# A change to a kernel

A Trainium2 kernel in raw Bass. Each change is traced through the code before it is run; then its result is given, and at the end why.

## The inputs

From the reference program:

~~~python
kernel_name = 'mk_xattn_seq_d4_seqx_r2_4c1af9'
~~~

The reference program's inputs, by name, type and shape:

~~~text
x: float32 [8, 512, 512]
ctx_2048: float32 [8, 512, 1024]
mask_S_fk1: float32 [512]
mask_S_fk0: float32 [512]
L0_xattn_Wq: float32 [512, 1024]
L0_xattn_Wk: float32 [1024, 1024]
L0_xattn_Wv: float32 [1024, 1024]
L0_xattn_Wo: float32 [1024, 512]
L0_xattn_bo: float32 [512]
L0_xattn_token_indices_A: int32 [2]
L0_xattn_token_indices_B: int32 [2]
L1_xattn_wq: float32 [512, 512]
L1_xattn_wk: float32 [1024, 128]
L1_xattn_wv: float32 [1024, 128]
L1_xattn_wo: float32 [512, 512]
L1_xattn_norm_w: float32 [512]
L2_xattn_wq: float32 [512, 512]
L2_xattn_wk: float32 [1024, 128]
L2_xattn_wv: float32 [1024, 128]
L2_xattn_wo: float32 [512, 512]
L2_xattn_norm_w: float32 [512]
L3_xattn_wq: float32 [512, 512]
L3_xattn_wk: float32 [1024, 128]
L3_xattn_wv: float32 [1024, 128]
L3_xattn_wo: float32 [512, 512]
L3_xattn_norm_w: float32 [512]
~~~

## The kernel

This version passes the check below. Parts that the changes do not touch are left out, as marked.

~~~python
from contextlib import ExitStack, contextmanager
import concourse.bass as bass
from concourse import mybir
P = 128
W = 512
F32 = mybir.dt.float32
F32R = mybir.dt.float32r
I32 = mybir.dt.int32
ALU = mybir.AluOpType
ACT = mybir.ActivationFunctionType
AX = mybir.AxisListType
B = 8
C = 512
CT = 1024
S = 512
# ... lines 16 to 19 left out
PROJ = INNER0 + LAYERS * KV
KT = S // P
QT = S // P
CK = C // P
EPS = 1e-5
SUPPRESS = 20.0
DMA = 16
SHIFT = 96
# ... lines 28 to 34 stand in the diff
    KB = PROJ // P
    VP = 3
    VB = KT * VP
    PAIRS = B // 2
    CHUNK_AT = {2 * j + 1: j for j in range(NCH)}
    FIRST_AT = {(0, 2 * i): i for i in range(len(first))}
    RAW = 3
# ... lines 42 to 47 stand in the diff
        def sem(n):
            return mem.enter_context(nc.semaphore(f"{name}_{n}"))
        w_hi = sb("w_hi", [P, KC, PROJ], F32R)
        w_lo = sb("w_lo", [P, KC, PROJ], F32R)
        c_hi = [sb(f"c_hi{i}", [P, KC, S], F32R) for i in range(2)]
# ... lines 53 to 59 stand in the diff
        c_rounded = sem("c_rounded")
# ... lines 61 to 66 stand in the diff
        k_taken = sem("k_taken")
        v_taken = sem("v_taken")
        k_stored = [sem(f"k_stored{i}") for i in range(2)]
        v_stored = [sem(f"v_stored{i}") for i in range(2)]
# ... lines 71 to 81 left out
        def w_place(n):
            if n < EARLY:
                return start_place("w", n)
# ... lines 85 to 90 stand in the diff
            body(0, False)
            with eng.Fori(1, PAIRS - 1) as bb:
                body(bb, False)
            body(PAIRS - 1, True)
        def weights_behind(bb, par, n, last):
            if isinstance(bb, int) and bb == 0 and par == 0 and 0 <= n < KB - EARLY:
                return EARLY + n
            return KB + n if last and par == 1 and n >= 0 else None
# ... lines 99 to 106 stand in the diff
                slot, count = w_place(n)
                src = (wk if n < KB else wv).rearrange("(k p) n -> p k n", p=P)
                sp.dma_start(raw[slot].rearrange("p (k n) -> p k n", k=KC), columns(src, n % KB))                    .then_inc(raw_in[slot], DMA)
            def load_c(b, place, j):
                slot, count = c_place(place, j)
                src = ctx_t[b].rearrange("(k p) s -> p k s", p=P)
                sp.dma_start(raw[slot].rearrange("p (k s) -> p k s", k=2), pair(src, j)).then_inc(raw_in[slot], DMA)
# ... lines 114 to 125 left out
            def keys(bb, last):
                for par in range(2):
# ... lines 128 to 134 stand in the diff
                            load_c_behind(0 if last and par == 1 else b + 1, b + 1, CHUNK_AT[n])
                        w = weights_behind(bb, par, n, last)
# ... lines 137 to 139 left out
            def values(bb, last):
                for par in range(2):
# ... lines 142 to 152 stand in the diff
                            sp.wait_ge(f_split if i else w_split, i if i else 2 * KB)
# ... lines 154 to 160 stand in the diff
        @block.scalar
        def _(act):
            def round_w(n):
                slot, count = w_place(n)
                act.wait_ge(raw_in[slot], count * DMA)
                act.activation(columns(w_hi, n % KB), raw[slot].rearrange("p (k n) -> p k n", k=KC), ACT.Copy)                    .then_inc(w_rounded, 1)
# ... lines 167 to 175 left out
            def keys(bb, last):
                for par in range(2):
                    b = bb * 2 + par
                    for n in range(KB):
# ... lines 180 to 186 stand in the diff
                        if n in CHUNK_AT:
                            round_c(b + 1, 1 - par, CHUNK_AT[n])
            def values(bb, last):
                for par in range(2):
                    b = bb * 2 + par
                    for n in range(VB):
# ... lines 193 to 199 stand in the diff
                            i = FIRST_AT[par, n - 1]
                            slot, count = f_place(i)
                            src, hi, lo = first[i]
                            act.wait_ge(raw_in[slot], count * DMA)
                            act.activation(hi, raw[slot].rearrange("p (k s) -> p k s", k=hi.shape[1]), ACT.Copy)                                .then_inc(f_rounded, 1)
# ... lines 205 to 210 left out
        def _(dve):
# ... lines 212 to 226 left out
            def keys(bb, last):
                for par in range(2):
                    b = bb * 2 + par
# ... lines 230 to 236 stand in the diff
                            rest_w(w)
                        if n in CHUNK_AT:
                            rest_c(b + 1, 1 - par, CHUNK_AT[n])
            def values(bb, last):
                for par in range(2):
                    b = bb * 2 + par
                    for n in range(VB):
                        if n in CHUNK_AT and not (last and par == 1):
                            rest_c(B + b + 1, 1 - par, CHUNK_AT[n])
                        if last and (par, n - 1) in FIRST_AT:
                            i = FIRST_AT[par, n - 1]
                            slot, count = f_place(i)
                            src, hi, lo = first[i]
# ... lines 250 to 276 stand in the diff
                for par in range(2):
# ... lines 278 to 299 stand in the diff
        self.layers = layers
        self.d = head
        self.T = inner // P
        self.H = P // head
        self.shared = shared_kv
        self.PASS = 4 * head // P
        self.NS = self.H // 2 * KT
        self.M = self.H * QT
        self.KHEADS = 1 if shared_kv else self.H
        assert self.M == 2 * self.NS and self.T % RING == 0
RING = 4
AHEAD = 3
def attention_layers(nc, name, kind, x_in, x_out, k_scratch, v_scratch, wq, wo, shared, norm_w=None,
                     bias=None):
    L, d, T, H, NS, M, PASS = kind.layers, kind.d, kind.T, kind.H, kind.NS, kind.M, kind.PASS
    N = L * B
    has_norm = norm_w is not None
    scale = d ** -0.5
    UT = T // RING
# ... lines 319 to 325 stand in the diff
    XT = CK if has_norm else CK // 2
    XC = CK // XT
    SQ = CK
    MS = 1 + PARTS
    EARLIER = 1 if has_norm else 0
    LOAD_AT = 2 if has_norm else 0
    RS = 4 if kind.shared else 1
    RES = 4 if kind.shared else 2
    UR = CK // RES
    with ExitStack() as mem:
        def sb(n, shape, dt):
            return mem.enter_context(nc.sbuf_tensor(f"{name}_{n}", shape, dt))
        def sem(n):
            return mem.enter_context(nc.semaphore(f"{name}_{n}"))
        wq_hi, wq_lo = (w[:, :, 0:T * P] for w in shared["wq"])
# ... lines 341 to 348 stand in the diff
        a_lo = sb("a_lo", [P, T, S], F32R)
        q_ops = sb("q_ops", [P, RING, H, PASS, S], F32R)
        k_ops = sb("k_ops", [P, RING, kind.KHEADS, PASS, S], F32R)
        v = sb("v", [P, KT, P], F32)
        probs = sb("probs", [P, NS, 2, S], F32)
        sums = sb("sums", [P, H // 2, 2, S], F32) if has_norm else probs[:, 0:H // 2]
        stage = sb("stage", [P, 2, S], F32)
# ... lines 356 to 359 left out
        if has_norm:
            w_raw = sb("w_raw", [P, 1, 4 * W], F32)
            qf = sb("qf", [P, S], F32)
            inv = sb("inv", [P, S], F32)
            sq = sb("sq", [P, CK, S], F32)
            ms = sb("ms", [P, 2, S], F32)
            nw = sb("nw", [P, CK], F32)
# ... lines 367 to 380 stand in the diff
        MAXB = 5 * (4, 7, 5) + (4,) if has_norm else (4, 5, 4, 5, 7, 4, 5, 4)
        SUMB = OUTB
        OB = (4, 5, 2, 3)
# ... lines 384 to 391 stand in the diff
        w_rounded = sem("w_rounded")
        w_split = sem("w_split")
        x_in_s = sem("x_in")
        x_hi_done = sem("x_hi_done")
        x_split = sem("x_split")
# ... lines 397 to 401 left out
        q_taken = sem("q_taken")
        q_hi = sem("q_hi")
# ... lines 404 to 422 left out
        res_in = [sem(f"res_in{i}") for i in range(RS)]
        added = sem("added")
# ... lines 425 to 430 stand in the diff
            return 0 if kind.shared else h
# ... lines 432 to 435 left out
        WCH = 2 * T * P * CK // (4 * W)
        HALF = WCH // 2
        def chunk(w, c):
            src = w.rearrange("(k p) n -> p k n", p=P)
            n = src.shape[1] // HALF
            return src[:, (c % HALF) * n:(c % HALF + 1) * n, :]
        def raw_chunk(c, slot):
            n = (CK if c < HALF else T) // HALF
            return w_raw[:, slot, :].rearrange("p (k n) -> p k n", k=n), range((c % HALF) * n, (c % HALF + 1) * n)
        block = mem.enter_context(nc.Block())
        X0 = P - d
        @block.sync
        def _(sp):
            def load_k(it, t, n=None):
                s = t % RING
                b, l = (0, 0) if n is None else (n % B, n // B)
                for i, part in enumerate((0, 1, 0)):
                    at = (i * d) % P
                    dst = as_f32(k_ops[at:at + d, s, :, (i * d) // P, :])
                    if kind.shared:
                        src = k_scratch[b, INNER0 // P + l, part][t * d:(t + 1) * d, :]
                        src = src.rearrange("(h p) s -> p h s", h=1)
                    else:
                        src = k_scratch[b, t, part].rearrange("(h p) s -> p h s", h=H)
                    sp.dma_start(dst, src).then_inc(k_in[s], DMA)
            def load_q(it, t):
                s = t % RING
                sp.wait_ge(q_lo, it * T + t + 1)
                for h in range(H):
                    for i, part in enumerate((qn_lo, qn_hi, qn_hi)):
                        at = (i * d) % P
                        sp.dma_start(as_f32(q_ops[at:at + d, s, h, (i * d) // P, :]),
                                     as_f32(part[h * d:(h + 1) * d, :])).then_inc(q_in[s], DMA)
            def load_v(t, n=None):
                b, l = (0, 0) if n is None else (n % B, n // B)
                src = v_scratch[b].rearrange("k p n -> p k n")
                if kind.shared:
# ... lines 473 to 510 stand in the diff
            load_v(0)
# ... lines 512 to 518 stand in the diff
            for t in range(AHEAD):
                load_q(0, t)
            with sp.Fori(0, N) as it:
                nxt = (it + 1) % N
                for t in range(T):
                    sp.wait_ge(scored, 1 + (it * T + t) * NS)
                    it_q, t_q = place(it, t + AHEAD)
                    load_k(it_q, t_q, it if t + AHEAD < T else nxt)
                    if t == LOAD_AT:
# ... lines 528 to 534 stand in the diff
                            sp.dma_start(w_raw[:, 0, :].rearrange("p (k n) -> p k n", k=CK),
                                         chunk(wq[nxt // B], 0)).then_inc(w_in[0], DMA)
                            sp.dma_start(nw[:, :], norm_w[nxt // B]).then_inc(nw_in, DMA)
                    if t == LOAD_AT and has_norm:
                        with sp.If(it % B == B - 1):
# ... lines 540 to 554 stand in the diff
                        sp.wait_ge(pv, 1 + (it * T + t + 1) * KT)
                        load_v((t + 1) % T, it if t + 1 < T else nxt)
# ... lines 557 to 561 left out
                for o in range(CK):
                    sp.wait_ge(added, CK + it * CK + o + 1)
                    sp.dma_start(x_out[it % B][o * P:(o + 1) * P, :], results[:, o % RES, :])\
                        .then_inc(stored[o % RES], DMA)
                    if o + RS < CK:
                        sp.dma_start(x_res[:, (o + RS) % RS, :],
                                     x_in[it % B][(o + RS) * P:(o + RS + 1) * P, :])\
                            .then_inc(res_in[(o + RS) % RS], DMA)
# ... lines 570 to 576 stand in the diff
            for t in range(AHEAD):
                sp.wait_ge(k_in[t], ring_count(N, t) * (3 * DMA))
                sp.wait_ge(q_in[t], ring_count(N, t) * (3 * H * DMA))
            sp.wait_ge(v_in, (N + 1 if kind.shared else N * T + 1) * DMA)
        @block.gpsimd
        def _(pool):
            for credit in (scored, pv, normed, *([den_taken] if has_norm else []), *stored):
# ... lines 584 to 590 stand in the diff
            pool.wait_ge(consts, 1)
# ... lines 592 to 600 stand in the diff
                    pool.tensor_tensor(sq[:, 0, :], sq[:, 0, :], sq[:, k, :], ALU.add).then_inc(sq_step, 1)
# ... lines 602 to 637 left out
        def _(act):
            def round_chunk(c, slot, count, l=0):
# ... lines 640 to 643 left out
                for i, k in enumerate(ks):
                    if c < HALF and has_norm:
                        ins = act.activation(wq_hi[:, k, :], raw[:, i, :], ACT.Copy, scale=nw[:, k:k + 1])
                    else:
# ... lines 648 to 662 stand in the diff
                    act.wait_ge(q_proj, it * T + t + 1)
                if not first:
                    it_p, t_p = (it, t - 1) if t > 0 else (it - 1, T - 1)
                    act.wait_ge(q_in[t_p % RING], ring_count(it_p, t_p) * (3 * H * DMA))
# ... lines 667 to 673 stand in the diff
                    ins = act.activation(q_ops[SHIFT:SHIFT + 1, t % RING, h, PASS - 1, :],
                                         ps[32 * h:32 * h + 1, TURNB, :], ACT.Copy)
                ins.then_inc(shifted, 1)
# ... lines 677 to 681 left out
            def round_output(it, t):
                act.wait_ge(normed, 1 + it * T + t + 1)
                act.activation(a_hi[:, t, :], stage[:, t % 2, :], ACT.Copy).then_inc(o_hi, 1)
            if has_norm:
                round_x(0, 0)
                squares(0)
# ... lines 688 to 694 stand in the diff
                act.wait_ge(w_split, HALF)
# ... lines 696 to 698 left out
            with act.Fori(0, N) as it:
                for t in range(T):
                    for s in range(NS):
# ... lines 702 to 709 stand in the diff
                            act.wait_ge(q_taken, (it + 1) * T)
# ... lines 711 to 728 left out
            if has_norm:
                round_q(N, AHEAD - 1)
        @block.vector
        def _(dve):
# ... lines 733 to 763 stand in the diff
                hi, lo = (wq_hi, wq_lo) if c < HALF else (wo_hi, wo_lo)
                for i, k in enumerate(ks):
                    if c < HALF and has_norm:
                        ins = dve.scalar_tensor_tensor(out=lo[:, k, :], in0=raw[:, i, :], scalar=nw[:, k:k + 1],
# ... lines 768 to 770 left out
                ins.then_inc(w_split, 1)
            def mean_square(n):
                dve.wait_ge(ssum_done, n + 1)
                dve.tensor_scalar(ms[:, 0, :], bank(SUMB), 1.0 / C, EPS, ALU.mult, ALU.add).then_inc(ms_step, 1)
            def invert_mean_square(n, i):
                w = S // PARTS
# ... lines 777 to 792 stand in the diff
                col = n % QT + 32 * (n // QT)
                dve.tensor_reduce(max_cols[:, col:col + 1], bank(MAXB[n]),
# ... lines 795 to 801 stand in the diff
                for i in parts:
# ... lines 803 to 813 left out
            def normalise(it, t):
                dve.wait_ge(recip_done, (it * T + t + 1) * PARTS)
                dve.tensor_tensor(stage[:, t % 2, :], bank(OUTB), stage[:, t % 2, :], ALU.mult).then_inc(normed, 1)
            if has_norm:
                split_x(0, 0)
                rest_chunk(0, 0, 1)
                mean_square(0)
# ... lines 821 to 830 stand in the diff
                if has_norm:
# ... lines 832 to 858 left out
                for o in range(CK):
# ... lines 860 to 868 left out
                    ins.then_inc(added, 1)
        @block.tensor
        def _(pe):
            bank_q = q_taken if has_norm else q_lo
# ... lines 873 to 879 stand in the diff
                        pe.wait_ge(w_split, 2 * (it // B) + 1)
                for k in tiles:
# ... lines 882 to 888 stand in the diff
            def maxima(it, t, n):
                s = t % RING
                if n == 0:
                    pe.wait_ge(k_in[s], ring_count(it, t) * (3 * DMA))
                    pe.wait_ge(q_in[s], ring_count(it, t) * (3 * H * DMA))
# ... lines 894 to 930 left out
            def denominators(it, t):
# ... lines 932 to 941 left out
                last.then_inc(den_done, 1)
            def project_out(o, tiles):
                for t in tiles:
                    for i, (w, a) in enumerate(((wo_hi, a_hi), (wo_hi, a_lo), (wo_lo, a_hi))):
                        last = pe.matmul(bank(OB[o]), w[:, t, o * P:(o + 1) * P], a[:, t, :],
# ... lines 947 to 966 stand in the diff
                for t in range(T):
                    for n in range(H // 2):
                        if t == 0 and n == 1:
                            pe.wait_ge(added, CK + it * CK)
# ... lines 971 to 1022 left out
                for o in range(2, CK):
# ... lines 1024 to 1031 stand in the diff
        shared = dict(wq=halves("wq", [P, CK, INNER0]), x=halves("x", [P, CK, S]))
        x_rows = a["x_t"][0].rearrange("(k p) s -> p k s", p=P)
# ... lines 1034 to 1040 stand in the diff
                         a["wq"], a["wo"], shared, norm_w=a["norm_w"])
def kernel(**inputs):
# ... lines 1043 to 1070 left out
~~~

## The check

Each version is built for the chip and then run in the instruction-level simulator with its race detector on. The run must end, and the outputs must be finite and agree with the reference within bounds. A version can fail by a data race, a semaphore race, a deadlock, NaN or inf, wrong values, a read of memory that it has not written, or a refusal by the build. The simulator fills memory that was never written with NaN and refuses most reads of bytes that still belong to an earlier tile. The race detector takes semaphore waits and drains, with what follows from them, as order. Queue order serves between TensorE's matmuls and transposes, except in the row-tile case below; on another engine it does not order a compute instruction's write after an earlier compute instruction's read, whatever the distance. It also counts as data races, when nothing orders them, two engines on one PSUM bank and 32-partition quadrant, reads included; two matmuls from different row tiles of one tiling mode into one bank and quadrant; and two Pool instructions in which different Q7 cores both read or both write the same 16 partitions, the cores being counted from each operand's start partition. A wait on an engine's compute instruction covers its earlier compute instructions. Most reads of SBUF or PSUM bytes last written under another tensor's name are refused, padding included.

## Change 1, to the kernel above

~~~diff
--- before.py
+++ after.py
@@ -28,7 +28,7 @@
 BIAS = 64
 def as_f32(ap):
     return ap.bitcast(F32)
-def project_contexts(nc, ctx_t, wk, wv, k_scratch, v_scratch, first):
+def project_contexts(nc, ctx_t, wk, wv, k_scratch, v_scratch, first, bias, bias_rows):
     name = "cp"
     KC = CT // P
     NCH = KC // 2
@@ -42,6 +42,8 @@
     START = [("c", 0), ("w", 0), *(("c", j) for j in range(1, NCH)), *(("w", n) for n in range(1, 5))]
     EARLY = 5
     LAST_RAW = RAW - 1
+    BANKS = 4
+    V_BANK = 2 * KB * PAIRS % BANKS
     with ExitStack() as mem:
         def sb(n, shape, dt):
             return mem.enter_context(nc.sbuf_tensor(f"{name}_{n}", shape, dt))
@@ -53,7 +55,19 @@
         c_lo = [sb(f"c_lo{i}", [P, KC, S], F32R) for i in range(2)]
         raw = [sb(f"raw{i}", [P, 2 * S], F32) for i in range(RAW)]
         out = [sb(f"out{i}", [P, 2, W], F32R) for i in range(2)]
-        ps = mem.enter_context(nc.psum_tensor(f"{name}_ps", [P, 2, W], F32))
+        PER = S // P
+        masks = sb("masks", [P, 2, PER], F32)
+        amount = sb("amount", [P, 2, PER], F32)
+        b_hi = sb("b_hi", [P, 2, PER], F32R)
+        b_lo = sb("b_lo", [P, 2, PER], F32R)
+        ind = sb("ind", [P, 2, PER], F32R)
+        key_i = sb("key_i", [P, PER], I32)
+        key = sb("key", [P, PER], F32)
+        tok_i = sb("tok_i", [P, 4], I32)
+        tok = sb("tok", [P, 4], F32)
+        tok_w = sb("tok_w", [P, 4], F32)
+        hit = sb("hit", [P, 4, PER], F32)
+        ps = mem.enter_context(nc.psum_tensor(f"{name}_ps", [P, BANKS, W], F32))
         raw_in = [sem(f"raw_in{i}") for i in range(RAW)]
         w_rounded = sem("w_rounded")
         w_split = sem("w_split")
@@ -61,6 +75,11 @@
         c_split = sem("c_split")
         f_rounded = sem("f_rounded")
         f_split = sem("f_split")
+        key_made = sem("key_made")
+        bias_in = sem("bias_in")
+        bias_step = sem("bias_step")
+        bias_made = sem("bias_made")
+        bias_out = sem("bias_out")
         k_done = sem("k_done")
         v_done = sem("v_done")
         k_hi = sem("k_hi")
@@ -85,6 +104,8 @@
             return LAST_RAW, len(START) // RAW + n - EARLY + 1
         def f_place(i):
             return LAST_RAW, len(START) // RAW + 2 * KB - EARLY + i + 1
+        def v_bank(n):
+            return (n + V_BANK) % BANKS
         def width(n):
             return W if n % VP < 2 else LAYERS * KV
         def pairs(eng, body):
@@ -99,8 +120,9 @@
         block = mem.enter_context(nc.Block())
         @block.gpsimd
         def _(pool):
-            for credit in (k_taken, v_taken, *k_stored, *v_stored):
+            for credit in (*k_stored, *v_stored):
                 pool.sem_inc(credit, 1)
+            pool.iota(key_i[:, :], pattern=[[1, PER]], base=0, channel_multiplier=PER).then_inc(key_made, 1)
         @block.sync
         def _(sp):
             def load_w(n):
@@ -128,7 +150,7 @@
                     b = bb * 2 + par
                     for n in range(KB):
                         m = par * KB + n
-                        sp.wait_ge(k_taken, 1 + b * KB + n + 1)
+                        sp.wait_ge(k_taken, b * KB + n + 1)
                         sp.dma_start(k_scratch[b, n].rearrange("c p s -> p c s"), as_f32(out[m % 2][:, :, :]))\
                             .then_inc(k_stored[m % 2], DMA)
                         if n in CHUNK_AT:
@@ -142,11 +164,16 @@
                     b = bb * 2 + par
                     for n in range(VB):
                         w = width(n)
-                        sp.wait_ge(v_taken, 1 + b * VB + n + 1)
+                        sp.wait_ge(v_taken, b * VB + n + 1)
                         sp.dma_start(v_scratch[b, n // VP][:, (n % VP) * W:(n % VP) * W + w],
                                      as_f32(out[n % 2][:, 0, 0:w])).then_inc(v_stored[n % 2], DMA)
                         if n in CHUNK_AT and not (last and par == 1):
                             load_c_behind(b + 1, B + b + 1, CHUNK_AT[n])
+                        if last and par == 1 and n == 0:
+                            sp.wait_ge(bias_made, 4)
+                            for i, rows in enumerate((b_hi, b_lo, ind)):
+                                sp.dma_start(bias_rows[2 * i:2 * i + 2].rearrange("r (p j) -> p r j", p=P),
+                                             as_f32(rows[:, :, :])).then_inc(bias_out, DMA)
                         if last and (par, n) in FIRST_AT:
                             i = FIRST_AT[par, n]
                             slot, count = f_place(i)
@@ -154,7 +181,13 @@
                             src, hi, lo = first[i]
                             sp.dma_start(raw[slot].rearrange("p (k s) -> p k s", k=hi.shape[1]), src)                                .then_inc(raw_in[slot], DMA)
             pairs(sp, keys)
+            for i, m in enumerate(("mask_a", "mask_b")):
+                sp.dma_start(masks[:, i, :], bias[m].rearrange("(p j) -> p j", p=P)).then_inc(bias_in, DMA)
+            for i, m in enumerate(("tok_a", "tok_b")):
+                sp.dma_start(tok_i[:, 2 * i:2 * i + 2], bias[m].rearrange("(a s) -> a s", a=1).broadcast_to((P, 2)))\
+                    .then_inc(bias_in, DMA)
             pairs(sp, values)
+            sp.wait_ge(bias_out, 3 * DMA)
             for i in range(2):
                 sp.wait_ge(k_stored[i], 1 + DMA * KB * PAIRS)
                 sp.wait_ge(v_stored[i], 1 + DMA * VB * PAIRS)
@@ -180,7 +213,7 @@
                         m = par * KB + n
                         act.wait_ge(k_done, b * KB + n + 1)
                         act.wait_ge(k_stored[m % 2], 1 + bb * (DMA * KB) + DMA * (m // 2))
-                        act.activation(out[m % 2][:, 0, :], ps[:, m % 2, :], ACT.Copy).then_inc(k_hi, 1)
+                        act.activation(out[m % 2][:, 0, :], ps[:, m % BANKS, :], ACT.Copy).then_inc(k_hi, 1)
                         w = weights_behind(bb, par, n - 1, last)
                         if w is not None:
                             round_w(w)
@@ -193,7 +226,7 @@
                         w = width(n)
                         act.wait_ge(v_done, b * VB + n + 1)
                         act.wait_ge(v_stored[n % 2], 1 + bb * (DMA * VB) + DMA * ((par * VB + n) // 2))
-                        act.activation(as_f32(out[n % 2][:, 0, 0:w]), ps[:, n % 2, 0:w], ACT.Copy).then_inc(v_taken, 1)
+                        act.activation(as_f32(out[n % 2][:, 0, 0:w]), ps[:, v_bank(n), 0:w], ACT.Copy).then_inc(v_taken, 1)
                         if n in CHUNK_AT and not (last and par == 1):
                             round_c(B + b + 1, 1 - par, CHUNK_AT[n])
                         if last and (par, n - 1) in FIRST_AT:
@@ -230,7 +263,7 @@
                     for n in range(KB):
                         m = par * KB + n
                         dve.wait_ge(k_hi, b * KB + n + 1)
-                        dve.tensor_tensor(out[m % 2][:, 1, :], ps[:, m % 2, :], as_f32(out[m % 2][:, 0, :]),
+                        dve.tensor_tensor(out[m % 2][:, 1, :], ps[:, m % BANKS, :], as_f32(out[m % 2][:, 0, :]),
                                           ALU.subtract).then_inc(k_taken, 1)
                         w = weights_behind(bb, par, n - 1, last)
                         if w is not None:
@@ -250,27 +283,53 @@
                             dve.wait_ge(f_rounded, i + 1)
                             dve.tensor_tensor(lo, raw[slot].rearrange("p (k s) -> p k s", k=hi.shape[1]), as_f32(hi),
                                               ALU.subtract).then_inc(f_split, 1)
+            def make_bias():
+                dve.wait_ge(bias_in, 4 * DMA)
+                dve.wait_ge(key_made, 1)
+                step = [0]
+                def then(ins):
+                    step[0] += 1
+                    ins.then_inc(bias_step, 1)
+                    dve.wait_ge(bias_step, step[0])
+                then(dve.tensor_scalar(amount[:, :, :], masks[:, :, :], -1.0, 1.0, ALU.mult, ALU.add))
+                then(dve.tensor_scalar(masks[:, :, :], amount[:, :, :], -SUPPRESS, None, ALU.mult))
+                dve.tensor_copy(b_hi[:, :, :], masks[:, :, :]).then_inc(bias_made, 1)
+                dve.wait_ge(bias_made, 1)
+                dve.tensor_tensor(b_lo[:, :, :], masks[:, :, :], as_f32(b_hi[:, :, :]), ALU.subtract)\
+                    .then_inc(bias_made, 1)
+                then(dve.tensor_copy(tok[:, :], tok_i[:, :]))
+                then(dve.tensor_scalar(tok_w[:, :], tok[:, :], 0.0, float(S), ALU.is_lt, ALU.mult))
+                then(dve.tensor_tensor(tok[:, :], tok[:, :], tok_w[:, :], ALU.add))
+                then(dve.tensor_copy(key[:, :], key_i[:, :]))
+                for i in range(4):
+                    then(dve.tensor_scalar(hit[:, i, :], key[:, :], tok[:, i:i + 1], None, ALU.is_equal))
+                then(dve.tensor_tensor(hit[:, 0, :], hit[:, 0, :], hit[:, 1, :], ALU.max))
+                then(dve.tensor_tensor(hit[:, 2, :], hit[:, 2, :], hit[:, 3, :], ALU.max))
+                then(dve.tensor_scalar(hit[:, 1, :], hit[:, 2, :], -1.0, 1.0, ALU.mult, ALU.add))
+                dve.tensor_tensor(ind[:, 0, :], hit[:, 0, :], hit[:, 1, :], ALU.mult).then_inc(bias_made, 1)
+                dve.tensor_copy(ind[:, 1, :], hit[:, 2, :]).then_inc(bias_made, 1)
             pairs(dve, keys)
             rest_w(2 * KB - 1)
+            make_bias()
             pairs(dve, values)
         @block.tensor
         def _(pe):
+            def behind(taken, at, distance):
+                if not isinstance(at, int) or at >= distance:
+                    pe.wait_ge(taken, at - distance + 1)
             def keys(bb, last):
                 for par in range(2):
                     b = bb * 2 + par
                     for n in range(KB):
                         m = par * KB + n
-                        if par == 0 and n < 2:
-                            pe.wait_ge(k_taken, 1 + b * KB)
-                        else:
-                            pe.wait_ge(k_taken, 1 + b * KB + n - 1)
+                        behind(k_taken, b * KB + n, 2 if m < 2 else BANKS)
                         for k in range(KC):
                             if n == 0 and k % 2 == 0:
                                 pe.wait_ge(c_split, b * NCH + k // 2 + 1)
                             if k == 0:
                                 pe.wait_ge(w_split, n + 1)
                             for i, (w, c) in enumerate(((w_hi, c_hi), (w_hi, c_lo), (w_lo, c_hi))):
-                                done = pe.matmul(ps[:, m % 2, :], w[:, k, n * P:(n + 1) * P], c[par][:, k, :],
+                                done = pe.matmul(ps[:, m % BANKS, :], w[:, k, n * P:(n + 1) * P], c[par][:, k, :],
                                                  start=(k == 0 and i == 0), stop=(k == KC - 1 and i == 2))
                         done.then_inc(k_done, 1)
             def values(bb, last):
@@ -278,22 +337,21 @@
                     b = bb * 2 + par
                     for n in range(VB):
                         w, t, c0 = width(n), n // VP, (n % VP) * W
-                        if par == 0 and n < 2:
-                            pe.wait_ge(v_taken, 1 + b * VB)
+                        if isinstance(b, int) and b == 0 and n < BANKS:
+                            pe.wait_ge(k_taken, B * KB - BANKS + n + 1)
                         else:
-                            pe.wait_ge(v_taken, 1 + b * VB + n - 1)
+                            behind(v_taken, b * VB + n, BANKS)
                         if n < VP:
                             pe.wait_ge(w_split, KB + (c0 + w) // P)
                         for k in range(KC):
                             if n == 0 and k % 2 == 0:
                                 pe.wait_ge(c_split, (B + b) * NCH + k // 2 + 1)
                             for i, (c, v) in enumerate(((c_hi, w_hi), (c_hi, w_lo), (c_lo, w_hi))):
-                                done = pe.matmul(ps[:, n % 2, 0:w], c[par][:, k, t * P:(t + 1) * P],
+                                done = pe.matmul(ps[:, v_bank(n), 0:w], c[par][:, k, t * P:(t + 1) * P],
                                                  v[:, k, c0:c0 + w],
                                                  start=(k == 0 and i == 0), stop=(k == KC - 1 and i == 2))
                         done.then_inc(v_done, 1)
             pairs(pe, keys)
-            pe.wait_ge(k_taken, 1 + B * KB)
             pairs(pe, values)
 class Kind:
     def __init__(self, layers, inner, head, shared_kv):
@@ -319,7 +377,7 @@
     PRE = (KT - 1, KT - 1) if has_norm else (KT,)
     SUMS = sum(PRE) - len(PRE)
     LATE = 1 if has_norm else 0
-    XAT = (M - 1,) if has_norm else (1, 6)
+    XAT = (M - 1,) if has_norm else (1, 4)
     OUT_AT = (2, 3, 5, NS - 1) if has_norm else (1, 2, 3)
     PARTS, EARLY = 4, (3 if has_norm else 2)
     SPLIT_AT = T - AHEAD
@@ -341,8 +399,8 @@
         wo_hi = sb("wo_hi", [P, T, C], F32R)
         wo_lo = sb("wo_lo", [P, T, C], F32R)
         x_hi, x_lo = shared["x"]
-        x_raw = sb("x_raw", [P, XT, S], F32)
-        x_res = sb("x_res", [P, RS, S], F32) if has_norm else x_raw[:, 1:2, :]
+        x_raw = sb("x_raw", [P, CK, S], F32)
+        x_res = sb("x_res", [P, RS, S], F32)
         qn_hi = sb("qn_hi", [P, S], F32R)
         qn_lo = sb("qn_lo", [P, S], F32R)
         a_hi = sb("a_hi", [P, T, S], F32R)
@@ -367,14 +425,6 @@
         else:
             w_raw = probs[:, 0:4].rearrange("p (a b) c s -> p a (b c s)", a=2)
             bo_cols = sb("bo_cols", [P, C // P], F32)
-            spare = probs[:, 0:4].rearrange("p a c s -> p (a c) s")
-            hit = spare[0:1, 0:4, :]
-            mrow, brow = spare[0:2, 4, :], spare[0:2, 5, :]
-            key_no, key_no_i = spare[0:1, 6, :], spare[0:1, 7, :].bitcast(I32)
-            b_hi, b_lo = brow.bitcast(F32R), stage[0:2, 0, :].bitcast(F32R)
-            ind = [stage[0:1, 1, :].bitcast(F32R), key_no.bitcast(F32R)]
-            tok_i = v[0:1, 0, 0:4].bitcast(I32)
-            tok, tok_w = v[0:1, 0, 4:8], v[0:1, 0, 8:12]
         ps = mem.enter_context(nc.psum_tensor(f"{name}_ps", [P, 8, W], F32))
         OUTB, DENB = 6, (3 if has_norm else 7)
         TURNB, QB = 4, 5
@@ -384,8 +434,6 @@
         consts = sem("consts")
         consts_v = sem("consts_v")
         rows_in = sem("rows_in")
-        brow_step = sem("brow_step")
-        bias_rows = sem("bias_rows")
         rows_set = sem("rows_set")
         w_in = [sem(f"w_in{i}") for i in range(2)]
         nw_in = sem("nw_in")
@@ -425,6 +473,8 @@
         stored = [sem(f"stored{i}") for i in range(RES)]
         def bank(i):
             return ps[:, i, :]
+        def q_bank(t, early):
+            return bank((QB, TURNB, OUTB)[t] if early else QB)
         def last_use(n):
             return max(m for m in range(n) if MAXB[m] == MAXB[n])
         def k_head(h):
@@ -473,38 +523,30 @@
                     sp.dma_start(v[:, :, :], src[:, :, bass.ds(INNER0 + l * KV, KV)]).then_inc(v_in, DMA)
                 else:
                     sp.dma_start(v[:, :, :], src[:, :, t * P:(t + 1) * P]).then_inc(v_in, DMA)
-            def load_x(b, c):
-                src = x_in[b].rearrange("(k p) s -> p k s", p=P)[:, c * XT:(c + 1) * XT, :]
+            def load_x(b):
+                src = x_in[b].rearrange("(k p) s -> p k s", p=P)
                 sp.dma_start(x_raw[:, :, :], src).then_inc(x_in_s, DMA)
             if has_norm:
-                load_x(0, 0)
+                load_x(0)
                 sp.dma_start(nw[:, :], norm_w[0]).then_inc(nw_in, DMA)
                 sp.dma_start(w_raw[:, 0, :].rearrange("p (k n) -> p k n", k=CK), chunk(wq[0], 0)).then_inc(w_in[0], DMA)
             else:
                 sp.dma_start(bo_cols[:, :], bias["bo"]).then_inc(rows_in, DMA)
-                for i, m in enumerate(("mask_a", "mask_b")):
-                    sp.dma_start(spare[i:i + 1, 4, :], bias[m].rearrange("(a s) -> a s", a=1)).then_inc(rows_in, DMA)
-                for i, m in enumerate(("tok_a", "tok_b")):
-                    sp.dma_start(tok_i[:, 2 * i:2 * i + 2], bias[m].rearrange("(a s) -> a s", a=1))\
-                        .then_inc(rows_in, DMA)
-                for t in range(AHEAD):
-                    load_k(0, t)
-                sp.wait_ge(bias_rows, 6)
-                sp.wait_ge(consts_v, 4)
-                sp.wait_ge(consts, 4)
-                sp.dma_start(raw_chunk(HALF, 0)[0], chunk(wo[0], HALF)).then_inc(w_in[0], DMA)
-                def spread(row):
-                    n = row.shape[0]
-                    return as_f32(row).rearrange("r (a s) -> r a s", a=1).broadcast_to((n, RING * H, S))
+                load_k(0, 0)
+                for c in range(HALF):
+                    sp.dma_start(raw_chunk(HALF + c, c)[0], chunk(wo[0], HALF + c)).then_inc(w_in[c], DMA)
+                def spread(row, n):
+                    rows = bias["rows"][row:row + n]
+                    return rows.rearrange("r (a s) -> r a s", a=1).broadcast_to((n, RING * H, S))
                 q_rows = as_f32(q_ops[:, :, :, PASS - 1, :]).rearrange("p s h n -> p (s h) n")
                 k_rows = as_f32(k_ops[:, :, :, PASS - 1, :]).rearrange("p s h n -> p (s h) n")
-                sp.dma_start(q_rows[BIAS:BIAS + 2], spread(b_hi)).then_inc(rows_set, DMA)
-                sp.dma_start(q_rows[BIAS + 2:BIAS + 4], spread(b_lo)).then_inc(rows_set, DMA)
-                for i in range(4):
-                    sp.dma_start(k_rows[BIAS + i:BIAS + i + 1], spread(ind[i % 2])).then_inc(rows_set, DMA)
-                sp.wait_ge(rows_set, 6 * DMA)
-                for c in range(1, HALF):
-                    sp.dma_start(raw_chunk(HALF + c, c)[0], chunk(wo[0], HALF + c)).then_inc(w_in[c], DMA)
+                sp.wait_ge(consts_v, 3)
+                sp.dma_start(q_rows[BIAS:BIAS + 4], spread(0, 4)).then_inc(rows_set, DMA)
+                sp.wait_ge(consts, 3)
+                for i in range(2):
+                    sp.dma_start(k_rows[BIAS + 2 * i:BIAS + 2 * i + 2], spread(4, 2)).then_inc(rows_set, DMA)
+                for t in range(1, AHEAD):
+                    load_k(0, t)
             if has_norm:
                 for t in range(AHEAD):
                     load_k(0, t)
@@ -512,7 +554,7 @@
             if has_norm:
                 sp.wait_ge(x_split, 1)
                 sp.wait_ge(sq_step, 1)
-                load_x(1, 0)
+                load_x(1)
                 sp.wait_ge(w_split, 1)
                 sp.dma_start(w_raw[:, 0, :].rearrange("p (k n) -> p k n", k=T), chunk(wo[0], 1))\
                     .then_inc(w_in[0], DMA)
@@ -528,7 +570,7 @@
                         sp.wait_ge(x_split, (it + 1 + EARLIER) * XC)
                         for i in range(RES):
                             sp.wait_ge(stored[i], 1 + it * (UR * DMA))
-                        load_x((it + 1 + EARLIER) % B, 0)
+                        load_x((it + 1 + EARLIER) % B)
                     if t == 0 and has_norm:
                         with sp.If(it % B == B - 1):
                             sp.wait_ge(w_split, 2 * (it // B) + 2)
@@ -540,15 +582,9 @@
                             sp.wait_ge(w_split, 2 * (it // B) + 3)
                             sp.dma_start(w_raw[:, 0, :].rearrange("p (k n) -> p k n", k=T),
                                          chunk(wo[nxt // B], 1)).then_inc(w_in[0], DMA)
-                    if t == SPLIT_AT:
-                        for c in range(1, XC):
-                            sp.wait_ge(x_split, (it + 1) * XC + c)
-                            load_x(nxt % B, c)
                     if t == T - 1:
                         src = x_in[it % B]
                         sp.wait_ge(added, CK + it * CK)
-                        if not has_norm:
-                            sp.wait_ge(x_split, (it + 2) * XC)
                         for o in range(RS):
                             sp.dma_start(x_res[:, o, :], src[o * P:(o + 1) * P, :]).then_inc(res_in[o], DMA)
                     if not kind.shared:
@@ -570,7 +606,7 @@
                 load_q(it + 1, AHEAD - 1)
             for i in range(RES):
                 sp.wait_ge(stored[i], 1 + N * UR * DMA)
-            sp.wait_ge(x_in_s, (N + 1 + EARLIER) * XC * DMA)
+            sp.wait_ge(x_in_s, (N + 1 + EARLIER) * DMA)
             if has_norm:
                 sp.wait_ge(w_in[0], (2 * L + 2) * DMA)
                 sp.wait_ge(nw_in, (L + 1) * DMA)
@@ -584,7 +620,7 @@
                 pool.sem_inc(credit, 1)
             pool.sem_inc(added, CK)
             if not has_norm:
-                pool.sem_inc(x_in_s, XC * DMA)
+                pool.sem_inc(x_in_s, DMA)
                 pool.sem_inc(x_hi_done, XC)
                 pool.sem_inc(x_split, XC)
             pool.memset(ident[:, :], 0.0).then_inc(consts, 1)
@@ -592,9 +628,8 @@
             pool.affine_select(out=ident[:, :], in_=ident[:, :], compare_op=ALU.not_equal, fill=1.0, base=0,
                                pattern=[[-1, P]], channel_multiplier=1).then_inc(consts, 1)
             if not has_norm:
-                pool.iota(key_no_i, pattern=[[1, S]], base=0, channel_multiplier=0).then_inc(consts, 1)
-                pool.wait_ge(consts, 3)
                 pool.memset(as_f32(k_ops[X0:SHIFT, :, :, PASS - 1, :]), 0.0).then_inc(consts, 1)
+                pool.memset(as_f32(k_ops[SHIFT:P, :, :, PASS - 1, :]), 1.0).then_inc(consts, 1)
             def sum_squares(n):
                 for k in range(1, CK):
                     pool.wait_ge(sq_step, n * SQ + k)
@@ -648,15 +683,15 @@
                         ins = act.activation((wq_hi if c < HALF else wo_hi)[:, k, :], raw[:, i, :], ACT.Copy)
                 ins.then_inc(w_rounded, 1)
             def round_x(n, c):
-                act.wait_ge(x_in_s, (n * XC + c + 1) * DMA)
-                act.activation(x_hi[:, c * XT:(c + 1) * XT, :], x_raw[:, :, :], ACT.Copy).then_inc(x_hi_done, 1)
+                act.wait_ge(x_in_s, (n + 1) * DMA)
+                act.activation(x_hi[:, c * XT:(c + 1) * XT, :], x_raw[:, c * XT:(c + 1) * XT, :], ACT.Copy).then_inc(x_hi_done, 1)
             def squares(n):
                 act.wait_ge(x_in_s, (n + 1) * DMA)
                 act.activation(sq[:, :, :], x_raw[:, :, :], ACT.Square).then_inc(sq_step, 1)
             def inv_rms(n):
                 act.wait_ge(ms_step, MS * (n + 1))
                 act.activation(inv[:, :], ms[:, 1, :], ACT.Sqrt, scale=scale * scale).then_inc(inv_done, 1)
-            def round_q(it, t, first=False):
+            def round_q(it, t, first=False, early=False):
                 if has_norm:
                     act.wait_ge(q_taken, it * T + t + 1)
                 else:
@@ -667,7 +702,7 @@
                 if has_norm:
                     act.activation(qn_hi[:, :], qf[:, :], ACT.Copy).then_inc(q_hi, 1)
                 else:
-                    act.activation(qn_hi[:, :], bank(QB), ACT.Copy, scale=scale).then_inc(q_hi, 1)
+                    act.activation(qn_hi[:, :], q_bank(t, early), ACT.Copy, scale=scale).then_inc(q_hi, 1)
             def shift(it, t):
                 act.wait_ge(turned, it * T + t + 1)
                 for h in range(H):
@@ -688,7 +723,7 @@
                 round_chunk(0, 0, 1)
                 inv_rms(0)
             for t in range(AHEAD - LATE):
-                round_q(0, t, first=(t == 0))
+                round_q(0, t, first=(t == 0), early=True)
             if not has_norm:
                 for c in range(HALF):
                     round_chunk(HALF + c, c, 1)
@@ -702,8 +737,8 @@
                         act.wait_ge(scored, 1 + (it * T + t) * NS + s + 1)
                         act.activation(probs[:, s], ps[:, 2 * (s % 2):2 * (s % 2) + 2, :], ACT.Exp)\
                             .then_inc(exped, 1)
-                        if t == SPLIT_AT and s in ((3,) if has_norm else (0, 3)):
-                            round_x(it + 1, 0 if has_norm else s // 3)
+                        if t == SPLIT_AT and s in ((3,) if has_norm else (0, 2)):
+                            round_x(it + 1, 0 if has_norm else s // 2)
                         if has_norm and t == T - 1 and s == NS - 1:
                             squares(it + 2)
                         if has_norm and t == 1 and s == NS - 1:
@@ -733,31 +768,8 @@
             dve.memset(max_cols[:, :], 0.0).then_inc(consts_v, 1)
             dve.memset(ones[:, :], 1.0).then_inc(consts_v, 1)
             dve.memset(as_f32(q_ops[X0:P, :, :, PASS - 1, :]), 0.0).then_inc(consts_v, 1)
-            dve.memset(as_f32(k_ops[SHIFT:P, :, :, PASS - 1, :]), 1.0).then_inc(consts_v, 1)
-            if not has_norm:
-                dve.wait_ge(rows_in, 5 * DMA)
-                dve.wait_ge(consts, 4)
-                step = [0]
-                def then(ins):
-                    step[0] += 1
-                    ins.then_inc(brow_step, 1)
-                    dve.wait_ge(brow_step, step[0])
-                then(dve.tensor_scalar(brow, mrow, -1.0, 1.0, ALU.mult, ALU.add))
-                then(dve.tensor_scalar(mrow, brow, -SUPPRESS, None, ALU.mult))
-                dve.tensor_copy(b_hi, mrow).then_inc(bias_rows, 1)
-                dve.wait_ge(bias_rows, 1)
-                dve.tensor_tensor(b_lo, mrow, as_f32(b_hi), ALU.subtract).then_inc(bias_rows, 1)
-                then(dve.tensor_copy(tok[:, :], tok_i[:, :]))
-                then(dve.tensor_scalar(tok_w[:, :], tok[:, :], 0.0, float(S), ALU.is_lt, ALU.mult))
-                then(dve.tensor_tensor(tok[:, :], tok[:, :], tok_w[:, :], ALU.add))
-                then(dve.tensor_copy(key_no, key_no_i))
-                for i in range(4):
-                    then(dve.tensor_scalar(hit[:, i, :], key_no, tok[:, i:i + 1], None, ALU.is_equal))
-                then(dve.tensor_tensor(hit[:, 0, :], hit[:, 0, :], hit[:, 1, :], ALU.max))
-                then(dve.tensor_tensor(hit[:, 2, :], hit[:, 2, :], hit[:, 3, :], ALU.max))
-                then(dve.tensor_scalar(hit[:, 1, :], hit[:, 2, :], -1.0, 1.0, ALU.mult, ALU.add))
-                dve.tensor_tensor(ind[0], hit[:, 0, :], hit[:, 1, :], ALU.mult).then_inc(bias_rows, 2)
-                dve.tensor_copy(ind[1], hit[:, 2, :]).then_inc(bias_rows, 2)
+            if has_norm:
+                dve.memset(as_f32(k_ops[SHIFT:P, :, :, PASS - 1, :]), 1.0).then_inc(consts_v, 1)
             def rest_chunk(c, slot, count):
                 dve.wait_ge(w_rounded, count)
                 raw, ks = raw_chunk(c, slot)
@@ -777,16 +789,16 @@
                 if i == 0:
                     dve.wait_ge(ms_step, MS * n + 1)
                 dve.reciprocal(ms[:, 1, i * w:(i + 1) * w], ms[:, 0, i * w:(i + 1) * w]).then_inc(ms_step, 1)
-            def take_q(it, t, first=False):
+            def take_q(it, t, first=False, early=False):
                 if has_norm:
                     dve.wait_ge(q_proj, it * T + t + 1)
                     if not first:
                         dve.wait_ge(q_lo, it * T + t)
                     dve.wait_ge(inv_done, it + 1)
-                    dve.tensor_tensor(qf[:, :], bank(QB), inv[:, :], ALU.mult).then_inc(q_taken, 1)
+                    dve.tensor_tensor(qf[:, :], q_bank(t, early), inv[:, :], ALU.mult).then_inc(q_taken, 1)
                 else:
                     dve.wait_ge(q_hi, it * T + t + 1)
-                    dve.scalar_tensor_tensor(out=qn_lo[:, :], in0=bank(QB), scalar=scale, in1=as_f32(qn_hi[:, :]),
+                    dve.scalar_tensor_tensor(out=qn_lo[:, :], in0=q_bank(t, early), scalar=scale, in1=as_f32(qn_hi[:, :]),
                                              op0=ALU.mult, op1=ALU.subtract).then_inc(q_lo, 1)
             def reduce_max(it, t, n):
                 dve.wait_ge(smax, (it * T + t) * M + n + 1)
@@ -795,7 +807,7 @@
                                   AX.X, ALU.max, negate=True).then_inc(reduced, 1)
             def split_x(n, c):
                 dve.wait_ge(x_hi_done, n * XC + c + 1)
-                dve.tensor_tensor(x_lo[:, c * XT:(c + 1) * XT, :], x_raw[:, :, :],
+                dve.tensor_tensor(x_lo[:, c * XT:(c + 1) * XT, :], x_raw[:, c * XT:(c + 1) * XT, :],
                                   as_f32(x_hi[:, c * XT:(c + 1) * XT, :]), ALU.subtract).then_inc(x_split, 1)
             def reciprocals(it, t, parts):
                 n = S // PARTS
@@ -821,10 +833,11 @@
                 for i in range(PARTS):
                     invert_mean_square(0, i)
             for t in range(AHEAD):
-                take_q(0, t, first=(t == 0))
+                take_q(0, t, first=(t == 0), early=True)
             if not has_norm:
                 for c in range(HALF):
                     rest_chunk(HALF + c, c, c + 1)
+                dve.wait_ge(rows_in, DMA)
             for n in range(M):
                 reduce_max(0, 0, n)
             with dve.Fori(0, N) as it:
@@ -873,7 +886,7 @@
             def sum_squares(n):
                 pe.wait_ge(sq_step, (n + 1) * SQ)
                 pe.matmul(bank(SUMB), ones[:, :], sq[:, 0, :], start=True, stop=True).then_inc(ssum_done, 1)
-            def project_q(it, t, tiles=range(CK), first=False):
+            def project_q(it, t, tiles=range(CK), first=False, early=False):
                 if t == 0 and 0 in tiles and has_norm:
                     pe.wait_ge(ms_step, MS * it + 1)
                     if not first:
@@ -882,7 +895,7 @@
                     if t == 0 and k % XT == 0:
                         pe.wait_ge(x_split, it * XC + k // XT + 1)
                     for i, (w, x) in enumerate(((wq_hi, x_hi), (wq_hi, x_lo), (wq_lo, x_hi))):
-                        last = pe.matmul(bank(QB), w[:, k, t * P:(t + 1) * P], x[:, k, :],
+                        last = pe.matmul(q_bank(t, early), w[:, k, t * P:(t + 1) * P], x[:, k, :],
                                          start=(k == 0 and i == 0), stop=(k == CK - 1 and i == 2))
                 if CK - 1 in tiles:
                     last.then_inc(q_proj, 1)
@@ -947,20 +960,19 @@
                                          start=(t == 0 and i == 0), stop=(t == T - 1 and i == 2))
                 if T - 1 in tiles:
                     last.then_inc(o_proj, 1)
-            pe.wait_ge(consts, 2)
-            pe.wait_ge(consts_v, 4)
-            if has_norm:
+            if has_norm:
+                pe.wait_ge(consts, 2)
+                pe.wait_ge(consts_v, 4)
                 sum_squares(0)
                 pe.wait_ge(w_split, 1)
             for t in range(AHEAD):
-                if t > 0:
-                    pe.wait_ge(bank_q, t)
-                project_q(0, t, first=(t == 0))
+                project_q(0, t, first=(t == 0), early=True)
             if not has_norm:
-                pe.wait_ge(rows_set, 6 * DMA)
+                pe.wait_ge(consts, 4)
+                pe.wait_ge(consts_v, 3)
+                pe.wait_ge(rows_set, 3 * DMA)
+            pe.wait_ge(bank_q, AHEAD)
             for n in range(M):
-                if n == MAXB.index(QB):
-                    pe.wait_ge(bank_q, AHEAD)
                 maxima(0, 0, n)
             turn(0, 0)
             with pe.Fori(0, N) as it:
@@ -1024,8 +1036,9 @@
                     project_out(o, range(T))
 def build(nc, a, out):
     k_scratch = nc.dram_tensor("k_scratch", (B, PROJ // P, 2, P, S), F32, kind="Internal").ap()
+    bias_rows = nc.dram_tensor("bias_rows", (6, S), F32, kind="Internal").ap()
     v_scratch = nc.dram_tensor("v_scratch", (B, KT, P, PROJ), F32, kind="Internal").ap()
-    bias = dict(bo=a["bo"], mask_a=a["mask_a"], mask_b=a["mask_b"], tok_a=a["tok_a"], tok_b=a["tok_b"])
+    bias = dict(bo=a["bo"], rows=bias_rows, mask_a=a["mask_a"], mask_b=a["mask_b"], tok_a=a["tok_a"], tok_b=a["tok_b"])
     with ExitStack() as mem:
         def halves(n, shape):
             return [mem.enter_context(nc.sbuf_tensor(f"{n}_{part}", shape, F32R)) for part in ("hi", "lo")]
@@ -1034,7 +1047,7 @@
         wq_rows = a["wq0"][0].rearrange("(k p) n -> p k n", p=P)
         first = [(x_rows[:, 2 * i:2 * i + 2, :], *(x[:, 2 * i:2 * i + 2, :] for x in shared["x"])) for i in range(2)]
         first += [(wq_rows[:, k:k + 1, :], *(w[:, k:k + 1, :] for w in shared["wq"])) for k in range(CK)]
-        project_contexts(nc, a["ctx_t"], a["wk"], a["wv"], k_scratch, v_scratch, first)
+        project_contexts(nc, a["ctx_t"], a["wk"], a["wv"], k_scratch, v_scratch, first, bias, bias["rows"])
         attention_layers(nc, "a0", Kind(1, INNER0, 64, False), a["x_t"], out, k_scratch, v_scratch,
                          a["wq0"], a["wo0"], shared, bias=bias)
         attention_layers(nc, "a1", Kind(LAYERS, INNER, 32, True), out, out, k_scratch, v_scratch,
~~~

### Trace

**Step 1. Inventory, in diff order.**
- `project_contexts` gains `bias, bias_rows`, `BANKS = 4` and `V_BANK = 2 * KB * PAIRS % BANKS`.
- Its SBUF gains `masks`, `amount`, `b_hi`, `b_lo`, `ind`, `key*`, `tok*`, `hit`, all tiny. `ps` grows from 2 to 4 banks.
- New semaphores are `key_made`, `bias_in`, `bias_step`, `bias_made`, `bias_out`. `v_bank(n)` is new.
- Pool drops the credits on `k_taken` and `v_taken` and adds an iota.
- SP's taken waits lose their 1. SP loads masks and tokens, and stores `bias_rows`.
- ACT reads `m % BANKS` and `v_bank(n)`, DVE reads `m % BANKS`. DVE gains `make_bias`.
- PE's waits become `behind(...)`, and the wait for all keys before `values` is removed.
- In attention, `XAT` becomes (1, 4), `x_raw` holds CK tiles, `x_res` is its own tensor, and the row building is gone.
- SP setup, `load_x`, Pool and DVE constants, `q_bank`, and the PE prologue change. `build` adds a DRAM tensor.

**Step 2. Credits.** With the Pool credit gone from `k_taken`, does every wait drop its 1? SP uses `b * KB + n + 1`, and PE uses `at - distance + 1`. `v_taken` is treated likewise. At integer `at` below the distance, PE skips the wait; those are first uses of a bank. The counts agree.

**Step 3. Key banks.** A pair has 2·KB tiles, and m restarts at 0 in every pair. If 2·KB % 4 is 2, the last tiles of a pair, m = 2KB−2 and 2KB−1, lie in banks 0 and 1. The next pair's m = 0 and 1 reuse those banks at distance 2. `2 if m < 2 else BANKS` covers exactly that. From m = 2 onward the distance of 4 is enough (m = 2 reuses bank 2, last used at distance 6). If 2·KB % 4 is 0, the distance is 4 everywhere and the special case is merely strict. The key loop is ordered for either parity.

**Step 4. What KB is.** `INNER0`, `LAYERS` and `KV` stand in left-out lines. `width` gives two chunks of 512 and one of `LAYERS * KV`, so INNER0 is 1024, or 8 tiles. `load_v` puts KV columns into `v`'s P columns, so KV is 128. KB is therefore 8 + LAYERS. The kernel name contains `d4`, and layer 0 plus LAYERS further layers would make 4 with LAYERS = 3, so KB = 11. That is a reading of the name, not a printed line. The special case at m < 2 has a purpose only for odd KB, which points the same way.

**Step 5. Crossing from keys to values.** `V_BANK` is 2·KB·4 % 4 = 0 for any KB, since `PAIRS = B // 2` is 4. Value tile n uses bank n % 4. The first four wait `k_taken >= B * KB - BANKS + n + 1`. That frees key index B·KB − 4 + n, which in the last pair is m = 2KB − 4 + n, in bank (2KB + n) % 4. Is that the bank of value tile n?

With KB = 11 the last pair has m = 0..21. Its last four tiles, 18, 19, 20, 21, lie in banks 2, 3, 0, 1. Value tile 0 writes bank 0. Its wait is `k_taken >= 85`, which is the taking of index 84, m = 18, bank 2. The last occupant of bank 0 is m = 20, index 86, taken at count 87. Value tile 1 writes bank 1, last occupied by m = 21 and taken at 88, but it waits only for 86. Value tiles 2 and 3 use banks 2 and 3, which were freed long before. With KB even, the bank and the wait agree.

**Step 6. Does another wait cover it?** The removed `pe.wait_ge(k_taken, 1 + B * KB)` used to cover all of it. What remains for value tile 0:
- `c_split` at (B+0)·NCH + 1..4: `rest_c` runs in the last batch after n = 1, 3, 5, 7. DVE is then at m = 18 at most.
- `w_split >= KB + 4`: `rest_w(KB + 3)` follows n = 4 in the last batch.

Neither reaches n = 9, which is m = 20. PE's own queue orders value tile 0 after m = 21's matmuls, but that says nothing about ACT's `out[m % 2][:, 0, :]` copy or DVE's subtract from bank 0. For value tile 1, `w_split >= KB + 8` means `rest_w(KB + 7)`, issued after n = 8, m = 19; m = 21 is not covered. Value tile 2 needs KB + 11 = 2KB, which does follow the last key, but that is too late for the two before it.

So PE writes bank 0 with nothing ordering it after the ACT and DVE reads of m = 20. The Trainium skill's PSUM page says two engines on one bank and quadrant, a TensorE write against a ScalarE or VectorE read, collide without arbitration and must be guarded by semaphore. For odd KB this is an unordered access, whatever the timing.

**Step 7. Bias building.** Are there unwritten reads? `masks` and `tok_i` have four DMAs before `bias_in >= 64`, and `key_i` has the iota and `key_made`. Each DVE step whose result a later DVE step reads is waited for on `bias_step`, or on `bias_made` for `b_hi`. SP waits `bias_made >= 4` before storing, and `bias_out` reaches 48 before the block ends. SP issues the loads ahead of `pairs(sp, values)`, while DVE runs `make_bias` before its values, so no cycle forms. The tok scalars are [P, 1] fp32. Closed.

**Step 8. Attention setup.** `q_rows[64:68]` is written after `consts_v >= 3`, the memset of X0:P. `k_rows` waits `consts >= 3`, the memset of 64..95; the memset of 96..127 touches other partitions. PE waits `consts >= 4`, `consts_v >= 3` and three row DMAs. The wo chunks go to slots 0 and 1 of `w_raw`, and no earlier spare rows live there now. Settled.

**Step 9. Early q banks.** Tiles 0, 1, 2 use banks 5, 4, 6, so no reuse occurs before `pe.wait_ge(bank_q, AHEAD)`, which precedes the maxima. In the norm layers bank 6 is also SUMB; `ms_step >= 1` in `project_q` at t = 0 follows its read. That holds.

**Step 10. x loads.** `x_in_s` is credited by 16, and `round_x(it + 1, ·)` waits (it + 2)·16, one load per iteration. Reload waits `x_split >= (it + 1) * XC`. Halves at s = 0 and 2 map to c = 0 and 1. The lines using `XAT` are left out, so its new 4 is not decided here. The SBUF total cannot be formed.

**Step 11. Weighing.** One fault is found: `V_BANK` assumes the bank count runs on over all pairs, while `m % BANKS` restarts per pair. With odd KB, value tiles 0 and 1 land in banks still being read, unordered on every schedule. With even KB nothing printed fails, and the riskiest access, value tile 0's first write, would be closed by its `k_taken` wait. The special case and the name make odd the likelier. A data race on PSUM banks 0 and 1 is the forecast.

Verdict before the run: it fails with a data race (chance of passing: 24 in 100).

### Result

The version failed with a data race.

~~~text
PsumBankConflict: PSUM bank conflict (core 0): PE WRITE(cp_ps) and the earlier Activation READ(cp_ps) both use PSUM bank 0, partitions 0-31, and nothing orders them: the earlier instruction is Activation instruction #142 and engine PE is only synchronized with Activation instructions through #137.
Prior Instruction I-1344 : ACT Activation wait:S[cp_k_stored0]>=689 out=[dt.float32r@cp_out0_set:[[1024, 128], [1, 512]]] in=[dt.float32@cp_ps_set:[[2048, 128], [1, 512]], 0, 1, 0] func=ActivationFunctionType.Copy  update:S[cp_k_hi]++1
Current Instruction I-3982 :  PE Matmult wait:S[cp_c_split]>=33 out=[dt.float32@cp_ps_set:[[2048, 128], [1, 512]]] in=[dt.float32r@cp_w_hi_set:[[11264, 128], [1, 512]], dt.float32r@cp_c_hi0_set:[[4096, 128], [1, 128]]] start_tensor_calc=True stop_tensor_calc=False tile_size=(128, 128) tile_position=(0, 0) 
~~~

## Trying a fix

Steps 5 and 6 found this. `cp_w_hi`'s pitch of 11264 gives `KB` = 11; `cp_k_stored0` >= 689 places the ACT read at `m` = 20, bank 0; `cp_c_split` >= 33 is value tile 0. `V_BANK` must come from one pair's tiles, since `m` restarts.

~~~diff
--- before.py
+++ after.py
@@ -44,5 +44,5 @@
     LAST_RAW = RAW - 1
     BANKS = 4
-    V_BANK = 2 * KB * PAIRS % BANKS
+    V_BANK = 2 * KB % BANKS
     with ExitStack() as mem:
         def sb(n, shape, dt):
~~~

`V_BANK` becomes 2, so value tiles 0 to 3 use banks 2, 3, 0, 1, those of `m` = 18 to 21, and each `k_taken` wait frees exactly its bank. `VB` is 12, a multiple of 4, so later reuse stays at distance 4. No count or size changes. The remaining risk is a hidden second fault: the reuse of `out` after the keys rests on left-out ACT lines, and `XAT` on left-out lines too. Chance of passing: 77 in 100.

The patched version failed with a data race.

~~~text
RaceCondition: Serialization hazard (Pool instruction with Q7 core 4 writing SBUF partitions 64-79 then Pool instruction with Q7 core 0 writing SBUF partitions 64-79): the earlier instruction is Pool instruction #9 and engine Pool is only synchronized with Pool instructions through #7 when the current instruction issues; two Q7 cores both reading, or both writing, the same 16 SBUF partitions at the same time can corrupt data and hang the Pool engine (seen on trn2 hardware). Make the Pool engine wait for the earlier instruction's completion before it issues the current one.
Earlier instruction:
I-6317 :  PL TensorScalarAffineSelect out=[dt.float32@a0_ident_set:[[128, 128], [1, 128]]] in=[R[Pool_val_1065353216_6318], dt.float32@a0_ident_set:[[128, 128], [1, 128]]] base=0 pattern=[[-1, 128]] channel_multiplier=1 compare_op=AluOpType.not_equal fill_value=nan  update:S[a0_consts]++1
[cut]
~~~

### A second try, on top of the first

The first fault is gone: the run now reports `a0_ident` in the attention block, a race which the bank conflict hid. The earlier instruction, Pool #9, is the `affine_select` on all 128 partitions of `ident`, so its core 4 writes 64-79. The message is cut before the current instruction; by the code it is the `memset` of `k_ops[X0:SHIFT]`, which starts at 64, so its core 0 writes 64-79. Change 1 removed `iota` together with `pool.wait_ge(consts, 3)`, which had stood between the two; step 8 missed this. `consts` is 1 after the first `memset` and 2 after `affine_select`, so a wait for 2 before the `k_ops` write restores the order. The second `memset` covers 96 to 127, which the first does not touch, so it needs no further wait.

~~~diff
--- before.py
+++ after.py
@@ -629,4 +629,5 @@
                                pattern=[[-1, P]], channel_multiplier=1).then_inc(consts, 1)
             if not has_norm:
+                pool.wait_ge(consts, 2)
                 pool.memset(as_f32(k_ops[X0:SHIFT, :, :, PASS - 1, :]), 0.0).then_inc(consts, 1)
                 pool.memset(as_f32(k_ops[SHIFT:P, :, :, PASS - 1, :]), 1.0).then_inc(consts, 1)
~~~

The wait is met by Pool's own two earlier instructions, so it cannot deadlock, and it covers both `k_ops` writes. No count changes: SP still sees 3 and PE 4 on `consts`. What remains is a further fault behind this one, in the attention prologue or in the left-out lines that use `XAT`, `added` and the separate `x_res`. The printed waits there hold, so passing is likelier than not. Chance of passing: 77 in 100.

The patched version passed the check.

The passing run confirms both edits together; the run of the first patch no longer reported the bank fault, without the second edit. The patched version was not run on a chip. The first edit puts each of the first four value tiles in the bank that its wait frees, and the second supplies a missing wait, so the patch cures the faults. It gives up only the overlap of `affine_select` with the two `k_ops` memsets; value tiles may still start before the last keys are taken. The first forecast's remark on `out` rested on left-out lines.

## Why change 1 failed

The rule for the banks: a write to a PSUM bank must be ordered after the earlier accesses of other engines to that bank and quadrant, so the wait that frees a bank must cover the last readers of that same bank. It comes from the check, and from the Trainium skill's PSUM page, where a colliding TensorE write and ScalarE read give error 1004 and wrong data. Before the change, `pe.wait_ge(k_taken, 1 + B * KB)` covered every key bank.

On hardware the run can go wrong in this way if the accesses overlap, or if value tile 0 overwrites m = 20 before it is read. Only one tile of matmuls, m = 21, lies between, and it orders neither ACT nor DVE; how often this would happen is not known.

The rule for the second fault: one Pool instruction after another is no barrier between Q7 cores, as the Trainium skill's GPSIMD Engine Reference states. The cores are counted from each operand's start partition, so operands that start at 0 and at 64 give the same 16 partitions to different cores. The later write needs a wait on the earlier one's completion. Before the change `pool.wait_ge(consts, 3)`, which counted `affine_select` as well as the iota, gave that order.

The trace in hindsight. The forecast was right. Step 5 decided it, and step 6 closed the other waits correctly. The message bears out step 4's reading of the kernel name: KB = 11. No message showed the like fault at bank 1 by itself.

Step 11's "With even KB nothing printed fails" is false. The lost Pool wait does not depend on KB, and the run of the first patch reported that race. Step 8 looked only at the partitions of the two `k_ops` memsets and did not test `affine_select` against them, so its "Settled" is false.

Step 10 left `XAT` to unseen lines; the patched version passed with (1, 4).

To carry over. When a phase's PSUM bank offset is derived from an earlier phase's tile count, compute the earlier phase's real last banks with its index restarts, and check that each new tile's wait frees the tile that last held that same bank. When a wait is removed along with an instruction that it counts, list what else it ordered.
